# A change to a kernel

A Trainium2 kernel in raw Bass. Each change is traced through the code before it is run; then its result is given, and at the end why.

## The inputs

From the reference program:

~~~python
kernel_name = 'mk_recurrent_d1_jaxref_r8_3ba1ff'
~~~

The reference program's inputs, by name, type and shape:

~~~text
L0_attn_hidden_states: float32 [16, 256, 128]
L0_attn_w_dec_attn: float32 [128, 128]
L0_attn_w_out: float32 [128, 256]
L0_attn_b_out: float32 [128]
L0_ffn_wqkv: float32 [2, 128, 1536]
L0_ffn_q_scale: float32 [2, 64]
L0_ffn_k_scale: float32 [2, 64]
L0_ffn_wo: float32 [2, 512, 128]
L0_ffn_ln_g: float32 [2, 128]
L0_ffn_ln_b: float32 [2, 128]
L0_ffn_w1: float32 [2, 128, 682]
L0_ffn_b1: float32 [2, 682]
L0_ffn_w2: float32 [2, 341, 128]
L0_ffn_b2: float32 [2, 128]
~~~

## The kernel

This version passes the check below. Parts that the changes do not touch are left out, as marked.

~~~python
import numpy as np
import concourse.bass as bass
from concourse import mybir
from contextlib import ExitStack
F32 = mybir.dt.float32
BF16 = mybir.dt.bfloat16
ALU = mybir.AluOpType
ACT = mybir.ActivationFunctionType
AXX = mybir.AxisListType.X
P = 128
BATCH = 16
SEQ = 256
TPS = SEQ // P
NT = BATCH * TPS
D = 128
HALF = D // 2
LAYERS = 2
HEADS = 8
DH = 64
# ... lines 20 to 22 left out
HID = int(D * 4 * 2 / 3)
HC = 114
NHC = 3
HSIZE = [HC, HC, HID - 2 * HC]
EPS = 1e-5
MASKED = -(2.0 ** 126)
QK_SCALE = 8.0
def program(nc, x, w_dec, w_outT, b_out, wqkv, qk_scale, wo, ln_gb, w1, b1, w2, b2,
            rope, masks, identity, out):
    with ExitStack() as ctx:
        def sb(name, shape, dt=F32):
            return ctx.enter_context(nc.sbuf_tensor(name, shape, dt))
        def sem(name):
            return ctx.enter_context(nc.semaphore(name))
        x_in = sb("x_in", [P, NT, D])
        x_res = sb("x_res", [P, NT, D])
        s_all = sb("s_all", [P, NT, D])
        h_shift = sb("h_shift", [P, NT, HALF])
        ident = sb("ident", [P, P])
        ident_bf = sb("ident_bf", [P, P], BF16)
        mask_f32 = sb("mask_f32", [P, 2 * 4 * P + 3 * P])
        mask_sb = sb("mask_sb", [P, 2 * 4 * P + 3 * P], BF16)
        win_mask = [mask_sb[:, t * 4 * P:(t + 1) * 4 * P] for t in range(TPS)]
        dec_mask = mask_sb[:, 8 * P:11 * P]
        rope_sb = sb("rope_sb", [P, 4, TPS, DH])
        rope_l = sb("rope_l", [P, 4, TPS, DH])
        qk_scale_sb = sb("qk_scale_sb", [P, LAYERS, 4, DH])
        w_dec_sb = sb("w_dec_sb", [P, D])
        w_out_sb = sb("w_out_sb", [P, 2, D])
        b_out_sb = sb("b_out_sb", [P, D])
        wqkv_sb = sb("wqkv_sb", [P, LAYERS, 3 * INNER])
        wo_sb = sb("wo_sb", [P, LAYERS, NCH, D])
# ... lines 55 to 59 left out
        w2_sb = sb("w2_sb", [HC, LAYERS, NHC, D])
        b2_sb = sb("b2_sb", [P, LAYERS, D])
        minus_half = sb("minus_half", [P, 2 * HEADS])
        stats = sb("stats", [P, TPS, 12])
        mean_var = sb("mean_var", [P, TPS, 2])
# ... lines 65 to 71 stand in the diff
        d_rden = sb("d_rden", [P, TPS])
        dp = sb("dp", [P, 3 * P])
        dpT = sb("dpT", [P, 3 * P])
        dctx = sb("dctx", [P, TPS, D])
        dctxT = sb("dctxT", [P, SEQ])
        x_stage = sb("x_stage", [P, TPS, D])
        hT = sb("hT", [P, SEQ + 1])
# ... lines 79 to 90 left out
        kT = sb("kT", [P, NCH, SEQ])
# ... lines 92 to 97 left out
        rden = sb("rden", [P, 2, 4])
        pT = sb("pT", [P, 2, 4 * P])
        o_sb = sb("o_sb", [P, INNER])
        oT = sb("oT", [P, NCH, P])
        hn = sb("hn", [P, TPS, D])
# ... lines 103 to 117 stand in the diff
        rstd_made = sem("rstd_made")
        xn_ready = sem("xn_ready")
        xn_saved = sem("xn_saved")
        xnT_ready = sem("xnT_ready")
# ... lines 122 to 129 stand in the diff
        drden_ready = sem("drden_ready")
        dpT_ready = sem("dpT_ready")
        dpT_copied = sem("dpT_copied")
        dctx_ready = sem("dctx_ready")
        dctx_scaled = sem("dctx_scaled")
        dctxT_ready = sem("dctxT_ready")
        dctxT_copied = sem("dctxT_copied")
        dout_ready = sem("dout_ready")
        tanh_done = sem("tanh_done")
# ... lines 139 to 158 left out
        v_copied = sem("v_copied")
# ... lines 160 to 176 left out
        hnT_ready = sem("hnT_ready")
        hnT_copied = sem("hnT_copied")
        up_ready = sem("up_ready")
        gelu_ready = sem("gelu_ready")
        hid_ready = sem("hid_ready")
# ... lines 182 to 191 stand in the diff
            return buf[:, bass.ds(TPS * s, TPS), :]
        def heads(ap):
            return ap.rearrange("p (h e) -> p h e", e=DH)
        def later(count):
            return not (isinstance(count, int) and count == 0)
        def swapped(ap):
            return ap.rearrange("p (h k e) -> p h k e", k=2, e=DH // 2)[:, :, ::-1, :]
        def table(i, t):
            return rope_l[:, i, t, :].unsqueeze(1).broadcast_to([P, HEADS, DH])
# ... lines 201 to 206 stand in the diff
            turn(-1, 1, {1, 2, 3, 4})
            with engine.Fori(0, BATCH - TPS) as s:
                for t in range(TPS):
                    turn(s, t, {0, 1, 2, 3, 4})
            turn(BATCH - 2, 0, {0, 1, 2, 3})
# ... lines 212 to 224 stand in the diff
            ]
            assert len(loads) == N_CONST
            for dst, src in loads:
                sp.dma_start(dst, src).then_inc(const_loaded, 16)
            with sp.Fori(0, LAYERS) as l:
                sp.wait_ge(seq_done, l * BATCH + BATCH)
                sp.dma_start(w1_sb[:], w1[bass.ds(l, 1)].rearrange("a p f -> (a p) f")).then_inc(w1_loaded, 16)
                with sp.Fori(0, BATCH) as s:
                    m = l * BATCH + s
                    sp.wait_ge(shifted, m * 32 + 32)
                    sp.wait_ge(x_done, m * TPS + TPS)
                    sp.dma_start(h_shift[1:P, bass.ds(TPS * s, TPS), :],
# ... lines 237 to 258 stand in the diff
                    pool.wait_ge(p_ready, 2 * n - 2)
                pool.tensor_tensor(rnorm[:, t, :], ssq_c[:], minus_half[:], ALU.pow).then_inc(rnorm_ready, 1)
            def q_sum(n, first):
                pool.wait_ge(qab_ready, n + 1)
                if not first:
                    pool.wait_ge(qT_ready, n)
                pool.tensor_tensor(qrot[:], qa[:], qb[:], ALU.add).then_inc(qrot_ready, 1)
            def k_sum(n, first):
                pool.wait_ge(kab_ready, n + 1)
                if not first:
                    pool.wait_ge(kT_ready, n)
                pool.tensor_tensor(krot[:], ka[:], kb[:], ALU.add).then_inc(krot_ready, 1)
            with pool.Fori(0, LAYERS) as l:
                n0 = l * NT
                pool.wait_ge(seq_done, l * BATCH + BATCH)
                def turn(s, t, steps):
                    n = n0 + TPS * s + t
                    if 2 in steps:
                        inverse_norms(t, n + 2, first=0 not in steps)
                        k_sum(n + 2, first=1 not in steps)
                    if 3 in steps:
                        q_sum(n + 3, first=2 not in steps)
                pipeline(pool, turn)
                with pool.Fori(0, BATCH) as s:
                    m = l * BATCH + s
                    inverse_std(m + BATCH)
                    pool.wait_ge(hn_ready, m + 1)
# ... lines 286 to 326 stand in the diff
            def token_shift(t, n):
                act.wait_ge(xT_ready, n + 1)
                act.activation(hT[0:HALF, t * P:(t + 1) * P], B[0][0:HALF, 0:P], ACT.Copy)
                act.activation(hT[HALF:P, t * P + 1:(t + 1) * P + 1], B[0][HALF:P, 0:P],
                               ACT.Copy).then_inc(hT_ready, 1)
            def squares(n, i, first):
                if not first:
# ... lines 334 to 336 left out
            def values(t, n, first, vmid_count):
                act.wait_ge(v_ready, n + 1)
                if not first:
# ... lines 340 to 342 left out
                act.activation(v_sb[:, t, :], B[2], ACT.Copy).then_inc(v_copied, 1)
            def q_transposed(n):
                act.wait_ge(qT_ready, n + 1)
                act.activation(qT[:].rearrange("p c n -> p (c n)"), B[6], ACT.Copy).then_inc(qT_copied, 1)
            def k_transposed(t, n):
                act.wait_ge(kT_ready, n + 1)
                act.activation(kT[:, :, t * P:(t + 1) * P], B[5].rearrange("p (c n) -> p c n", c=NCH),
                               ACT.Copy).then_inc(kT_copied, 1)
            def exps(t, n, e):
                act.wait_ge(nbias_ready, 2 * n + e + 1)
                for j in range(4):
                    h = 2 * j + e
                    ins = act.activation(prob[:, e, j * P:(j + 1) * P], B[3 + e][:, j * P:(j + 1) * P], ACT.Exp,
                                         bias=nbias[:, e, j:j + 1], scale=rnorm[:, t, h:h + 1],
                                         accum_out=den[:, e, j:j + 1])
                ins.then_inc(p_ready, 1)
            with act.Fori(0, LAYERS) as l:
                n0 = l * NT
                act.wait_ge(xn_saved, BATCH)
                act.wait_ge(seq_done, l * BATCH + BATCH)
                act.activation(x_stage[:], x_res[:, 0:TPS, :], ACT.Copy).then_inc(x_staged, TPS)
                def turn(s, t, steps):
                    n = n0 + TPS * s + t
                    u = 1 - t
                    if 0 in steps:
                        act.wait_ge(pTo_ready, n + 1)
                        act.activation(pT[:, 1, :], B[2], ACT.Copy).then_inc(pTo_copied, 1)
                    if 1 in steps:
                        exps(u, n + 1, 0)
                    if 3 in steps:
                        token_shift(u, n + 3)
                    if 1 in steps:
                        exps(u, n + 1, 1)
                    if 3 in steps:
                        squares(n + 3, 0, first=2 not in steps)
                    if 0 in steps:
                        act.wait_ge(oT_ready, n + 1)
                        act.activation(oT[:].rearrange("p c n -> p (c n)"), B[5], ACT.Copy).then_inc(oT_copied, 1)
                    if 3 in steps:
                        squares(n + 3, 1, first=2 not in steps)
                    if 2 in steps:
                        q_transposed(n + 2)
                        values(t, n + 2, first=0 not in steps, vmid_count=l * BATCH + s + 1)
                        k_transposed(t, n + 2)
                    if 4 in steps:
                        stage(s + 2, t, n + 4)
                pipeline(act, turn)
                def gelus(m):
                    for j in range(NHC):
                        act.wait_ge(up_ready, m * NHC + j + 1)
                        H = HSIZE[j]
                        act.activation(gl[0:H, j, :], B[j][0:H, SEQ:2 * SEQ], ACT.Gelu,
                                       bias=b1_l[0:H, NHC + j:NHC + j + 1]).then_inc(gelu_ready, 1)
                gelus(l * BATCH)
                with act.Fori(1, BATCH) as s:
# ... lines 398 to 419 stand in the diff
                for t in range(TPS):
                    ins = dve.bn_aggr(mean_var[:, t, :], stats[:, t, 0:6])
# ... lines 422 to 482 stand in the diff
                    dve.wait_ge(rnorm_ready, n)
                dve.tensor_reduce(ssq[:], sq[:], AXX, ALU.add).then_inc(ssq_summed, 1)
                dve.wait_ge(ssq_summed, n + 1)
                dve.tensor_scalar(ssq_c[:], ssq[:], 1e-24, None, ALU.max).then_inc(ssq_ready, 1)
            def rope_q(t, n, first):
                dve.wait_ge(sq_ready, 2 * n + 1)
                if not first:
                    dve.wait_ge(qrot_ready, n)
                dve.tensor_tensor(heads(qa[:]), heads(B[0]), table(0, t), ALU.mult)
                dve.tensor_tensor(qb[:].rearrange("p (h k e) -> p h k e", k=2, e=DH // 2), swapped(B[0]),
                                  table2(1, t), ALU.mult).then_inc(qab_ready, 1)
            def normed_k(t, n):
                dve.wait_ge(rnorm_ready, n + 1)
                dve.wait_ge(k_ready, n + 1)
                dve.tensor_tensor(heads(khat[:]), heads(B[1]),
                                  rnorm[:, t, HEADS:2 * HEADS].unsqueeze(2).broadcast_to([P, HEADS, DH]),
                                  ALU.mult).then_inc(khat_ready, 1)
            def rope_k(t, n, first):
                dve.wait_ge(khat_ready, n + 1)
                if not first:
                    dve.wait_ge(krot_ready, n)
                dve.tensor_tensor(heads(ka[:]), heads(khat[:]), table(2, t), ALU.mult)
                dve.tensor_tensor(kb[:].rearrange("p (h k e) -> p h k e", k=2, e=DH // 2), swapped(khat[:]),
                                  table2(3, t), ALU.mult).then_inc(kab_ready, 1)
            def middle_values(n):
                dve.wait_ge(v_copied, n + 1)
                dve.tensor_copy(v_mid[0:WIN, :], v_sb[0:WIN, 1, :])
                dve.tensor_copy(v_mid[WIN:P, :], v_sb[WIN:P, 0, :]).then_inc(vmid_ready, 1)
            def maxima(t, n, e):
# ... lines 512 to 515 left out
                dve.scalar_tensor_tensor(out=nbias[:, e, :], in0=smax[:, e, :], scalar=-1.0,
                                         in1=rnorm[:, t, e:HEADS:2], op0=ALU.mult,
                                         op1=ALU.mult).then_inc(nbias_ready, 1)
            with dve.Fori(0, LAYERS) as l:
                n0 = l * NT
                dve.wait_ge(seq_done, l * BATCH + BATCH)
                for i in range(4):
                    dve.tensor_tensor(rope_l[:, i], rope_sb[:, i],
                                            qk_scale_sb[:, bass.ds(l, 1), i, :].broadcast_to([P, TPS, DH]), ALU.mult)
# ... lines 525 to 527 left out
                def turn(s, t, steps):
                    n = n0 + TPS * s + t
                    u = 1 - t
                    if 0 in steps:
                        dve.wait_ge(p_ready, 2 * n + 2)
                        dve.reciprocal(rden[:], den[:]).then_inc(rden_ready, 1)
                        dve.wait_ge(pTe_ready, n + 1)
                        dve.tensor_copy(pT[:, 0, :], B[6]).then_inc(pTe_copied, 1)
                    if 1 in steps:
                        if t == 0:
                            middle_values(n + 1)
                        maxima(u, n + 1, 0)
                    if 2 in steps:
                        normed_k(t, n + 2)
                    if 1 in steps:
                        maxima(u, n + 1, 1)
                    if 0 in steps:
                        dve.wait_ge(rden_ready, n + 1)
                        dve.wait_ge(o_ready, n + 1)
                        dve.tensor_tensor(o_sb[:].rearrange("p (j e d) -> p j e d", e=2, d=DH),
                                          B[7].rearrange("p (j e d) -> p j e d", e=2, d=DH),
                                          rden[:].rearrange("p e j -> p j e").unsqueeze(3).broadcast_to([P, 4, 2, DH]),
                                          ALU.mult).then_inc(o_scaled, 1)
                    if 2 in steps:
                        rope_k(t, n + 2, first=1 not in steps)
                    if 3 in steps:
                        rope_q(u, n + 3, first=2 not in steps)
                        sums(n + 3, first=2 not in steps)
                    if 0 in steps:
                        dve.wait_ge(y_ready, n + 1)
                        xt = tile(x_res, TPS * s + t)
                        dve.tensor_tensor(xt, B[7][:, 0:D], xt, ALU.add).then_inc(x_done, 1)
                pipeline(dve, turn)
                def norm(s, m):
                    dve.wait_ge(shifted, 32 * m + 64)
                    dve.wait_ge(x_done, TPS * m + TPS)
                    for t in range(TPS):
                        dve.bn_stats(stats[:, t, 0:6], x_res[:, bass.ds(TPS * s + t, 1), 0:HALF].rearrange("p a d -> p (a d)"))
# ... lines 566 to 571 left out
                    dve.tensor_scalar(var_eps[:], mean_var[:, :, 1], EPS, None, ALU.add).then_inc(var_made, 1)
                def norm_apply(s, m, first=False):
                    dve.wait_ge(rstd_made, BATCH + m + 1)
                    if not first:
                        dve.wait_ge(hnT_ready, m)
                    for t in range(TPS):
                        norm_scale(hn[:, t, 0:HALF],
                                   x_res[:, bass.ds(TPS * s + t, 1), 0:HALF].rearrange("p a d -> p (a d)"), t)
                        norm_scale(hn[:, t, HALF:D], tile(h_shift, TPS * s + t), t, hn_ready if t == TPS - 1 else None)
                def normed(m):
                    dve.wait_ge(hnT_ready, m + 1)
                    dve.tensor_scalar(hnT[:], B[6][:, 0:SEQ], ln_l[:, 0:1], ln_l[:, 1:2], ALU.mult,
                                      ALU.add).then_inc(hnT_copied, 1)
                def hidden(m):
                    for j in range(NHC):
                        H = HSIZE[j]
                        dve.wait_ge(gelu_ready, m * NHC + j + 1)
                        dve.scalar_tensor_tensor(out=hidT[0:H, j, :], in0=B[j][0:H, 0:SEQ],
                                                 scalar=b1_l[0:H, j:j + 1],
                                                 in1=gl[0:H, j, :], op0=ALU.add, op1=ALU.mult).then_inc(hid_ready, 1)
                def added(s, m):
                    dve.wait_ge(b2_added, m + 1)
                    dve.wait_ge(down_ready, m + 1)
                    xp = pair(x_res, s)
                    dve.tensor_tensor(xp, psum[:, 3:5, 0:D], xp, ALU.add).then_inc(seq_done, 1)
                norm(0, l * BATCH)
                norm_apply(0, l * BATCH, first=True)
                norm(1, l * BATCH + 1)
                normed(l * BATCH)
                def turn(s, ahead):
                    m = l * BATCH + s
                    if ahead > 0:
                        norm_apply(s + 1, m + 1)
                    hidden(m)
                    if ahead > 0:
                        normed(m + 1)
                    if ahead > 1:
                        norm(s + 2, m + 2)
                    added(s, m)
                with dve.Fori(0, BATCH - 2) as s:
# ... lines 612 to 694 stand in the diff
                    pe.wait_ge(qab_ready, n)
                    pe.wait_ge(sq_ready, 2 * n - 1)
                pe.transpose(B[0][:, 0:P], x_stage[:, t, :], ident[:]).then_inc(xT_ready, 1)
            def project(l, t, i, ready):
# ... lines 699 to 701 left out
            def transpose4(bank, src, inc):
                for c in range(4):
                    ins = pe.transpose(bank[:, c * P:(c + 1) * P], src[:, c * P:(c + 1) * P], ident[:])
                ins.then_inc(inc, 1)
            def scores(t, n, e):
# ... lines 707 to 710 left out
                pe.matmul(S, ident_bf[:], win_mask[t], start=True, stop=False, skip_group_check=True)
                for j in range(4):
                    o = slice(j * P, (j + 1) * P)
                    if t == 0:
                        ins = pe.matmul(S[:, o], qT[r, j, :], kT[r, j, 0:P], start=False, stop=j == 3,
                                        skip_group_check=True)
                    else:
                        pe.matmul(S[0:WIN, o].rearrange("p (w k) -> p w k", w=2), qT[r, j, 0:WIN],
                                  kT[r, j, :].rearrange("p (w k) -> p w k", k=WIN)[:, 2:0:-1, :], start=False,
                                  stop=j == 3, skip_group_check=True)
                        ins = pe.matmul(S[WIN:P, o], qT[r, j, WIN:P], kT[r, j, P:2 * P], start=False, stop=j == 3,
                                        skip_group_check=True)
                ins.then_inc(s_ready, 1)
            def apply_values(t, n, s_count):
                pe.wait_ge(v_copied, n + 1)
# ... lines 726 to 736 left out
            def output(l, n):
                pe.wait_ge(oT_copied, n + 1)
                for c in range(NCH):
                    ins = pe.matmul(B[7][:, 0:D], oT[:, c, :],
# ... lines 741 to 743 left out
            with pe.Fori(0, LAYERS) as l:
                n0 = l * NT
                pe.wait_ge(seq_done, l * BATCH + BATCH)
                def turn(s, t, steps):
                    n = n0 + TPS * s + t
                    u = 1 - t
# ... lines 750 to 758 stand in the diff
                        scores(u, n + 1, 0)
                    if 2 in steps:
                        if 0 in steps:
                            pe.wait_ge(pTo_copied, n + 1)
                        elif 1 in steps:
                            pe.wait_ge(v_copied, n + 2)
                        project(l, t, 2, v_ready)
                    if 3 in steps:
                        x_transpose(u, n + 3, first=2 not in steps)
                    if 1 in steps:
                        scores(u, n + 1, 1)
                    if 0 in steps:
                        apply_values(t, n, l * BATCH + s + 1)
                    if 3 in steps:
                        pe.wait_ge(hT_ready, n + 4)
                        project(l, u, 0, q_ready)
                    if 0 in steps:
                        pe.wait_ge(o_scaled, n + 1)
                        transpose4(B[5], o_sb, oT_ready)
                    if 3 in steps:
                        if 2 in steps:
                            pe.wait_ge(khat_ready, n + 3)
                        project(l, u, 1, k_ready)
                    if 2 in steps:
                        pe.wait_ge(qrot_ready, n + 3)
                        transpose4(B[6], qrot, qT_ready)
                    if 0 in steps:
                        output(l, n)
                    if 2 in steps:
                        pe.wait_ge(krot_ready, n + 3)
                        transpose4(B[5], krot, kT_ready)
                pipeline(pe, turn)
                def hn_transpose(m):
                    pe.wait_ge(hn_ready, m + 1)
                    for t in range(TPS):
                        ins = pe.transpose(B[6][:, t * P:(t + 1) * P], hn[:, t, :], ident[:])
                    ins.then_inc(hnT_ready, 1)
                def up(m):
                    pe.wait_ge(hnT_copied, m + 1)
                    for j in range(NHC):
                        H = HSIZE[j]
                        pe.matmul(B[j][0:H, SEQ:2 * SEQ], w1_sb[:, HID + j * HC:HID + j * HC + H], hnT[:], start=True,
                                  stop=True)
                        pe.matmul(B[j][0:H, 0:SEQ], w1_sb[:, j * HC:j * HC + H], hnT[:], start=True,
                                  stop=True).then_inc(up_ready, 1)
                def down(m):
                    pe.wait_ge(seq_done, BATCH + m)
                    for j in range(NHC):
                        H = HSIZE[j]
                        pe.wait_ge(hid_ready, m * NHC + j + 1)
                        for t in range(TPS):
                            ins = pe.matmul(B[3 + t][:, 0:D], hidT[0:H, j, t * P:(t + 1) * P],
# ... lines 811 to 814 left out
                pe.wait_ge(x_done, n0 + NT)
# ... lines 816 to 822 left out
def constants():
    a, b = np.arange(WIN)[:, None], np.arange(WIN)[None, :]
    causal, band, none = b <= a, b >= a, np.zeros((WIN, WIN), bool)
    first = np.block([[causal, none], [band, causal]])
# ... lines 827 to 831 left out
    masks = np.where(seen, 0.0, MASKED).astype(np.float32)
# ... lines 833 to 844 left out
    rope = tables.reshape(4, TPS, P, DH).transpose(2, 0, 1, 3)
    return (np.ascontiguousarray(rope, dtype=np.float32), np.ascontiguousarray(masks),
            np.eye(P, dtype=np.float32))
def kernel(**inputs):
# ... lines 849 to 856 left out
    rope, masks, identity = constants()
# ... lines 858 to 881 left out
~~~

## The check

Each version is built for the chip and then run in the instruction-level simulator with its race detector on. The run must end, and the outputs must be finite and agree with the reference within bounds. A version can fail by a data race, a semaphore race, a deadlock, NaN or inf, wrong values, a read of memory that it has not written, or a refusal by the build. The simulator fills memory that was never written with NaN and refuses most reads of bytes that still belong to an earlier tile.

## Change 1, to the kernel above

~~~diff
--- before.py
+++ after.py
@@ -65,7 +65,7 @@
         var_eps = sb("var_eps", [P, TPS])
         rstd = sb("rstd", [P, TPS])
         xn = sb("xn", [P, TPS, D])
-        xnT = sb("xnT", [P, SEQ])
+        xnT = sb("xnT", [P, 2, SEQ])
         dq = sb("dq", [P, SEQ])
         d_nmax = sb("d_nmax", [P, TPS])
         d_den = sb("d_den", [P, TPS])
@@ -103,15 +103,16 @@
         hnT = sb("hnT", [P, SEQ])
         gl = sb("gl", [HC, NHC, SEQ])
         hidT = sb("hidT", [HC, NHC, SEQ])
-        gate = sb("gate", [P, 2, 4 * D])
-        fin = sb("fin", [P, 2, 4 * D])
+        gate = sb("gate", [P, NT // 4, 4 * D])
         psum = ctx.enter_context(nc.psum_tensor("psum", [P, 8, 512], F32))
         B = [psum[:, i, :] for i in range(8)]
         seq_done = sem("seq_done")
-        x_loaded = sem("x_loaded")
+        x_loaded = [sem(f"x_loaded{i}") for i in range(3)]
+        dec_loaded = sem("dec_loaded")
         const_loaded = sem("const_loaded")
         w1_loaded = sem("w1_loaded")
-        const_made = sem("const_made")
+        half_made = sem("half_made")
+        masks_made = sem("masks_made")
         shifted = sem("shifted")
         aggregated = sem("aggregated")
         var_made = sem("var_made")
@@ -122,8 +123,6 @@
         xnT_copied = sem("xnT_copied")
         dq_ready = sem("dq_ready")
         dq_copied = sem("dq_copied")
-        u_ready = sem("u_ready")
-        u_saved = sem("u_saved")
         ds_ready = sem("ds_ready")
         dmax_ready = sem("dmax_ready")
         dp_ready = sem("dp_ready")
@@ -182,10 +181,15 @@
         b2_added = sem("b2_added")
         down_ready = sem("down_ready")
         silu_ready = sem("silu_ready")
-        gated = sem("gated")
-        fin_ready = sem("fin_ready")
-        stored = [sem(f"stored{i}") for i in range(2)]
-        N_CONST = 15
+        pool_gated = sem("pool_gated")
+        dve_gated = sem("dve_gated")
+        pool_done = sem("pool_done")
+        dve_done = sem("dve_done")
+        stored = sem("stored")
+        N_DEC = 5
+        N_CONST = 11
+        CHUNKS = [(0, 1), (1, 4), (4, BATCH)]
+        DVE_CHUNKS = [0, 1, 3, 4, 6, 7]
         def tile(buf, n):
             return buf[:, bass.ds(n, 1), :].rearrange("p a d -> p (a d)")
         def pair(buf, s):
@@ -201,6 +205,16 @@
         def table2(i, t):
             return rope_l[:, i, t, :].rearrange("p (k e) -> p k e", k=2).unsqueeze(1).broadcast_to(
                 [P, HEADS, 2, DH // 2])
+        def dec_pipeline(engine, turn):
+            def peeled(s):
+                turn(s, s % 2, {k for k in range(-1, 5) if 0 <= s + k < BATCH})
+            for s in range(-4, 2):
+                peeled(s)
+            with engine.Fori(1, BATCH // 2 - 2) as i:
+                for parity in range(2):
+                    turn(2 * i + parity, parity, {-1, 0, 1, 2, 3, 4})
+            for s in range(BATCH - 4, BATCH + 1):
+                peeled(s)
         def pipeline(engine, turn):
             turn(-2, 1, {3})
             turn(-1, 0, {2, 3, 4})
@@ -212,13 +226,36 @@
             turn(BATCH - 2, 1, {0, 1, 2})
             turn(BATCH - 1, 0, {0, 1})
             turn(BATCH - 1, 1, {0})
+        def four(buf, c):
+            return buf[:, 4 * c:4 * c + 4, :].rearrange("p n d -> p (n d)")
+        def final(engine, chunks, gated, done):
+            engine.wait_ge(tanh_done, BATCH)
+            for c, before in zip(chunks + [None], [None] + chunks):
+                if c is not None:
+                    engine.wait_ge(silu_ready, c + 1)
+                    engine.tensor_tensor(gate[:, c, :], gate[:, c, :], four(s_all, c),
+                                         ALU.mult).then_inc(gated, 1)
+                if before is not None:
+                    engine.wait_ge(gated, chunks.index(before) + 1)
+                    engine.tensor_tensor(gate[:, before, :], gate[:, before, :], four(x_in, before),
+                                         ALU.add).then_inc(done, 1)
         block = ctx.enter_context(nc.Block())
         @block.sync
         def _(sp):
-            sp.dma_start(x_in[:], x.rearrange("(n p) d -> p n d", p=P)).then_inc(x_loaded, 16)
+            def load_x(i):
+                a, b = CHUNKS[i]
+                sp.dma_start(x_in[:, a * TPS:b * TPS, :],
+                             x.rearrange("(n p) d -> p n d", p=P)[:, a * TPS:b * TPS, :]).then_inc(x_loaded[i], 16)
+            load_x(0)
+            dec_loads = [(ident[:], identity), (w_dec_sb[:], w_dec), (mask_f32[:, 8 * P:], masks[:, 8 * P:]),
+                         (w_out_sb[:], w_outT), (b_out_sb[:], b_out.partition_broadcast(P))]
+            assert len(dec_loads) == N_DEC
+            for dst, src in dec_loads:
+                sp.dma_start(dst, src).then_inc(dec_loaded, 16)
+            load_x(1)
+            load_x(2)
             loads = [
-                (ident[:], identity), (mask_f32[:], masks), (rope_sb[:], rope), (w_dec_sb[:], w_dec),
-                (w_out_sb[:], w_outT), (b_out_sb[:], b_out.partition_broadcast(P)),
+                (mask_f32[:, 0:8 * P], masks[:, 0:8 * P]), (rope_sb[:], rope),
                 (qk_scale_sb[:], qk_scale.partition_broadcast(P)),
                 (wqkv_sb[:, 0, :], wqkv[0]), (wqkv_sb[:, 1, :], wqkv[1]), (wo_sb[:, 0], wo[0]), (wo_sb[:, 1], wo[1]),
                 (ln_sb[:], ln_gb), (b1_sb[:], b1), (w2_sb[:], w2), (b2_sb[:], b2.partition_broadcast(P)),
@@ -237,22 +274,31 @@
                                  x_res[0:P - 1, bass.ds(TPS * s, TPS), HALF:D]).then_inc(shifted, 16)
                     sp.dma_start(h_shift[0:1, bass.ds(TPS * s + 1, 1), :],
                                  x_res[P - 1:P, bass.ds(TPS * s, 1), HALF:D]).then_inc(shifted, 16)
+            by_dve = by_pool = 0
             for c in range(NT // 4):
-                sp.wait_ge(fin_ready, c + 1)
+                if c in DVE_CHUNKS:
+                    by_dve += 1
+                    sp.wait_ge(dve_done, by_dve)
+                else:
+                    by_pool += 1
+                    sp.wait_ge(pool_done, by_pool)
                 sp.dma_start(out.rearrange("(n p) d -> p n d", p=P)[:, 4 * c:4 * c + 4, :],
-                             fin[:, c % 2, :].rearrange("p (n d) -> p n d", n=4)).then_inc(stored[c % 2], 16)
-            for i in range(2):
-                sp.wait_ge(stored[i], 16 * (NT // 8))
+                             gate[:, c, :].rearrange("p (n d) -> p n d", n=4)).then_inc(stored, 16)
+            sp.wait_ge(stored, 16 * (NT // 4))
         @block.gpsimd
         def _(pool):
-            pool.wait_ge(const_made, 3)
+            pool.wait_ge(half_made, 1)
             def inverse_std(i):
                 pool.wait_ge(var_made, i + 1)
                 pool.tensor_tensor(rstd[:], var_eps[:], minus_half[:, 0:TPS], ALU.pow).then_inc(rstd_made, 1)
-            with pool.Fori(0, BATCH) as s:
-                inverse_std(s)
-                pool.wait_ge(xn_ready, s + 1)
-                pool.tensor_copy(pair(x_res, s), xn[:]).then_inc(xn_saved, 1)
+            def dec_turn(s, parity, steps):
+                if 3 in steps:
+                    pool.wait_ge(xn_ready, s + 4)
+                    pool.tensor_copy(pair(x_res, s + 3), xn[:]).then_inc(xn_saved, 1)
+                if 4 in steps:
+                    inverse_std(s + 4)
+            dec_pipeline(pool, dec_turn)
+            pool.wait_ge(const_loaded, 16 * N_CONST)
             def inverse_norms(t, n, first):
                 pool.wait_ge(ssq_ready, n + 1)
                 if not first:
@@ -286,41 +332,39 @@
                     pool.tensor_tensor(pair(x_res, s), pair(x_res, s),
                                        b2_sb[:, bass.ds(l, 1), :].broadcast_to([P, TPS, D]),
                                        ALU.add).then_inc(b2_added, 1)
-            for c in range(NT // 4):
-                g = gate[:, c % 2, :]
-                pool.wait_ge(tanh_done, BATCH)
-                pool.wait_ge(silu_ready, c + 1)
-                pool.tensor_tensor(g, g, s_all[:, 4 * c:4 * c + 4, :].rearrange("p n d -> p (n d)"),
-                                   ALU.mult).then_inc(gated, 1)
+            final(pool, [c for c in range(NT // 4) if c not in DVE_CHUNKS],
+                  pool_gated, pool_done)
         @block.scalar
         def _(act):
+            act.wait_ge(dec_loaded, 16 * N_DEC)
+            act.activation(mask_sb[:, 8 * P:], mask_f32[:, 8 * P:], ACT.Copy)
+            act.activation(ident_bf[:], ident[:], ACT.Copy).then_inc(masks_made, 1)
+            def dec_turn(s, parity, steps):
+                if 2 in steps:
+                    act.wait_ge(xnT_ready, s + 3)
+                    act.activation(xnT[:, parity, :], B[0][:, 0:SEQ], ACT.Copy).then_inc(xnT_copied, 1)
+                if 0 in steps:
+                    act.wait_ge(dpT_ready, s + 1)
+                    act.activation(dpT[:], B[3][:, 0:3 * P], ACT.Copy).then_inc(dpT_copied, 1)
+                if -1 in steps:
+                    act.wait_ge(seq_done, s)
+                    act.activation(pair(s_all, s - 1), pair(s_all, s - 1), ACT.Tanh).then_inc(tanh_done, 1)
+                if 1 in steps:
+                    act.wait_ge(dmax_ready, s + 2)
+                    for t in range(TPS):
+                        a, b = t * P, t * P + (t + 1) * P
+                        ins = act.activation(dp[:, a:b], B[2][:, a:b], ACT.Exp, bias=d_nmax[:, t:t + 1],
+                                             accum_out=d_den[:, t:t + 1])
+                    ins.then_inc(dp_ready, 1)
+                if 2 in steps:
+                    act.wait_ge(dq_ready, s + 3)
+                    act.activation(dq[:], B[1][:, 0:SEQ], ACT.Copy).then_inc(dq_copied, 1)
+                if 0 in steps:
+                    act.wait_ge(dctxT_ready, s + 1)
+                    act.activation(dctxT[:], B[5][:, 0:SEQ], ACT.Copy).then_inc(dctxT_copied, 1)
+            dec_pipeline(act, dec_turn)
             act.wait_ge(const_loaded, 16 * N_CONST)
-            act.activation(mask_sb[:], mask_f32[:], ACT.Copy)
-            act.activation(ident_bf[:], ident[:], ACT.Copy).then_inc(const_made, 1)
-            def dec_transposed(s):
-                act.wait_ge(xnT_ready, s + 1)
-                act.activation(xnT[:], B[0][:, 0:SEQ], ACT.Copy).then_inc(xnT_copied, 1)
-                act.wait_ge(dq_ready, s + 1)
-                act.activation(dq[:], B[1][:, 0:SEQ], ACT.Copy).then_inc(dq_copied, 1)
-            def dec_exp(s):
-                act.wait_ge(dmax_ready, s + 1)
-                for t in range(TPS):
-                    a, b = t * P, t * P + (t + 1) * P
-                    ins = act.activation(dp[:, a:b], B[2][:, a:b], ACT.Exp, bias=d_nmax[:, t:t + 1],
-                                         accum_out=d_den[:, t:t + 1])
-                ins.then_inc(dp_ready, 1)
-            def dec_rest(s):
-                act.wait_ge(dctxT_ready, s + 1)
-                act.activation(dctxT[:], B[5][:, 0:SEQ], ACT.Copy).then_inc(dctxT_copied, 1)
-                act.wait_ge(seq_done, s + 1)
-                act.activation(pair(s_all, s), pair(s_all, s), ACT.Tanh).then_inc(tanh_done, 1)
-            dec_transposed(0)
-            with act.Fori(0, BATCH - 1) as s:
-                dec_exp(s)
-                dec_transposed(s + 1)
-                dec_rest(s)
-            dec_exp(BATCH - 1)
-            dec_rest(BATCH - 1)
+            act.activation(mask_sb[:, 0:8 * P], mask_f32[:, 0:8 * P], ACT.Copy).then_inc(masks_made, 1)
             def stage(s, t, n):
                 act.wait_ge(xT_ready, n - TPS + 1)
                 act.activation(x_stage[:, t, :], tile(x_res, TPS * s + t), ACT.Copy).then_inc(x_staged, 1)
@@ -398,22 +442,21 @@
                     gelus(l * BATCH + s)
             act.wait_ge(seq_done, (LAYERS + 1) * BATCH)
             for c in range(NT // 4):
-                if c >= 2:
-                    act.wait_ge(fin_ready, c - 1)
-                act.activation(gate[:, c % 2, :], x_res[:, 4 * c:4 * c + 4, :].rearrange("p n d -> p (n d)"),
+                act.activation(gate[:, c, :], x_res[:, 4 * c:4 * c + 4, :].rearrange("p n d -> p (n d)"),
                                ACT.Silu).then_inc(silu_ready, 1)
         @block.vector
         def _(dve):
             dve.memset(hT[HALF:P, 0:1], 0.0)
+            dve.memset(minus_half[:], -0.5).then_inc(half_made, 1)
             dve.memset(h_shift[0:1, :, :], 0.0).then_inc(shifted, 32)
-            dve.memset(minus_half[:], -0.5).then_inc(const_made, 2)
-            dve.wait_ge(x_loaded, 16)
-            dve.wait_ge(const_loaded, 16 * N_CONST)
             def norm_scale(dst, src, t, inc=None):
                 ins = dve.tensor_scalar(dst, src, mean_var[:, t, 0:1], rstd[:, t:t + 1], ALU.subtract, ALU.mult)
                 if inc is not None:
                     ins.then_inc(inc, 1)
             def dec_stats(s):
+                for i, (begin, _) in enumerate(CHUNKS):
+                    if isinstance(s, int) and s == begin:
+                        dve.wait_ge(x_loaded[i], 16)
                 for t in range(TPS):
                     ins = dve.bn_stats(stats[:, t, 0:6], tile(x_in, TPS * s + t))
                 dve.drain()
@@ -422,61 +465,48 @@
                 ins.then_inc(aggregated, 1)
                 dve.wait_ge(aggregated, s + 1)
                 dve.tensor_scalar(var_eps[:], mean_var[:, :, 1], EPS, None, ALU.add).then_inc(var_made, 1)
-            def dec_norm(s):
+            def dec_norm(s, first):
                 dve.wait_ge(rstd_made, s + 1)
-                if later(s):
+                if not first:
                     dve.wait_ge(xnT_ready, s)
                     dve.wait_ge(xn_saved, s)
                 norm_scale(xn[:, 0, :], tile(x_in, TPS * s), 0)
                 norm_scale(xn[:, 1, :], tile(x_in, TPS * s + 1), 1, xn_ready)
-            def dec_saves(s):
-                dve.wait_ge(u_ready, s + 1)
-                dve.tensor_tensor(pair(s_all, s), B[6][:, 0:SEQ].rearrange("p (t d) -> p t d", t=TPS),
-                                  b_out_sb[:].unsqueeze(1).broadcast_to([P, TPS, D]), ALU.add).then_inc(u_saved, 1)
             def dec_max(s):
                 dve.wait_ge(ds_ready, s + 1)
                 for t in range(TPS):
                     a, b = t * P, t * P + (t + 1) * P
                     ins = dve.tensor_reduce(d_nmax[:, t:t + 1], B[2][:, a:b], AXX, ALU.max, negate=True)
                 ins.then_inc(dmax_ready, 1)
-            def dec_rest(s, ahead):
-                dve.wait_ge(dp_ready, s + 1)
-                dve.reciprocal(d_rden[:], d_den[:]).then_inc(drden_ready, 1)
-                dve.wait_ge(dpT_ready, s + 1)
-                dve.tensor_copy(dpT[:], B[3][:, 0:3 * P]).then_inc(dpT_copied, 1)
-                dve.wait_ge(drden_ready, s + 1)
-                dve.wait_ge(dctx_ready, s + 1)
-                for t in range(TPS):
-                    ins = dve.tensor_scalar(dctx[:, t, :], B[4][:, t * D:(t + 1) * D], d_rden[:, t:t + 1], None,
-                                            ALU.mult)
-                ins.then_inc(dctx_scaled, 1)
-                if ahead:
-                    dec_saves(s + 1)
-            def dec_out(s):
-                dve.wait_ge(u_saved, s + 1)
-                dve.wait_ge(dout_ready, s + 1)
-                dve.tensor_tensor(pair(s_all, s), B[7][:, 0:SEQ].rearrange("p (t d) -> p t d", t=TPS), pair(s_all, s),
-                                  ALU.add).then_inc(seq_done, 1)
-            dec_stats(0)
-            dec_norm(0)
-            dec_stats(1)
-            dec_saves(0)
-            dec_max(0)
-            dec_norm(1)
-            dec_stats(2)
-            def dec_turn(s, ahead):
-                dec_rest(s, ahead)
-                if ahead:
+            def dec_turn(s, parity, steps):
+                if 0 in steps:
+                    if -1 in steps:
+                        dve.wait_ge(dctx_scaled, s)
+                    dve.wait_ge(dp_ready, s + 1)
+                    dve.reciprocal(d_rden[:], d_den[:]).then_inc(drden_ready, 1)
+                if -1 in steps:
+                    if 4 in steps and isinstance(s, int):
+                        dve.wait_ge(dec_loaded, 16 * N_DEC)
+                    dve.wait_ge(dout_ready, s)
+                    dve.tensor_tensor(pair(s_all, s - 1),
+                                      B[7 - parity][:, 0:SEQ].rearrange("p (t d) -> p t d", t=TPS),
+                                      b_out_sb[:].unsqueeze(1).broadcast_to([P, TPS, D]),
+                                      ALU.add).then_inc(seq_done, 1)
+                if 1 in steps:
                     dec_max(s + 1)
-                dec_out(s)
-                if ahead > 1:
-                    dec_norm(s + 2)
-                if ahead > 2:
-                    dec_stats(s + 3)
-            with dve.Fori(0, BATCH - 3) as s:
-                dec_turn(s, 3)
-            for s in range(BATCH - 3, BATCH):
-                dec_turn(s, BATCH - 1 - s)
+                if 0 in steps:
+                    dve.wait_ge(drden_ready, s + 1)
+                    dve.wait_ge(dctx_ready, s + 1)
+                    for t in range(TPS):
+                        ins = dve.tensor_scalar(dctx[:, t, :], B[4][:, t * D:(t + 1) * D], d_rden[:, t:t + 1], None,
+                                                ALU.mult)
+                    ins.then_inc(dctx_scaled, 1)
+                if 3 in steps:
+                    dec_norm(s + 3, first=2 not in steps)
+                if 4 in steps:
+                    dec_stats(s + 4)
+            dec_pipeline(dve, dec_turn)
+            dve.wait_ge(const_loaded, 16 * N_CONST)
             def sums(n, first):
                 dve.wait_ge(sq_ready, 2 * n + 2)
                 if not first:
@@ -612,83 +642,62 @@
                     turn(s, 2)
                 turn(BATCH - 2, 1)
                 turn(BATCH - 1, 0)
-            for c in range(NT // 4):
-                dve.wait_ge(gated, c + 1)
-                if c >= 2:
-                    dve.wait_ge(stored[c % 2], 16 * (c // 2))
-                dve.tensor_tensor(fin[:, c % 2, :], gate[:, c % 2, :],
-                                  x_in[:, 4 * c:4 * c + 4, :].rearrange("p n d -> p (n d)"),
-                                  ALU.add).then_inc(fin_ready, 1)
+            final(dve, DVE_CHUNKS, dve_gated, dve_done)
         @block.tensor
         def _(pe):
+            pe.wait_ge(dec_loaded, 16 * N_DEC)
+            def dec_turn(s, parity, steps):
+                if 2 in steps:
+                    pe.wait_ge(xn_ready, s + 3)
+                    for t in range(TPS):
+                        ins = pe.transpose(B[0][:, t * P:(t + 1) * P], xn[:, t, :], ident[:])
+                    ins.then_inc(xnT_ready, 1)
+                if 0 in steps:
+                    pe.wait_ge(dp_ready, s + 1)
+                    for c in range(3):
+                        ins = pe.transpose(B[3][:, c * P:(c + 1) * P], dp[:, c * P:(c + 1) * P], ident[:])
+                    ins.then_inc(dpT_ready, 1)
+                if -1 in steps:
+                    pe.wait_ge(dctxT_copied, s)
+                    for t in range(TPS):
+                        ins = pe.matmul(B[7 - parity][:, t * D:(t + 1) * D], dctxT[:, t * P:(t + 1) * P],
+                                        w_out_sb[:, 1, :], start=False, stop=True, skip_group_check=True)
+                    ins.then_inc(dout_ready, 1)
+                if 1 in steps:
+                    if 0 not in steps:
+                        pe.wait_ge(masks_made, 1)
+                    pe.wait_ge(dq_copied, s + 2)
+                    pe.matmul(B[2][:, 0:3 * P], ident_bf[:], dec_mask, start=True, stop=False, skip_group_check=True)
+                    for t in range(TPS):
+                        a, b = t * P, t * P + (t + 1) * P
+                        ins = pe.matmul(B[2][:, a:b], dq[:, t * P:(t + 1) * P], xnT[:, 1 - parity, 0:(t + 1) * P],
+                                        start=False, stop=t == TPS - 1, skip_group_check=True)
+                    ins.then_inc(ds_ready, 1)
+                if 0 in steps:
+                    pe.wait_ge(dpT_copied, s + 1)
+                    pe.wait_ge(xn_saved, s + 1)
+                    pe.matmul(B[4][:, 0:D], dpT[:, 0:P], tile(x_res, TPS * s), start=True, stop=True)
+                    pe.matmul(B[4][:, D:2 * D], dpT[:, P:2 * P], tile(x_res, TPS * s), start=True, stop=False)
+                    pe.matmul(B[4][:, D:2 * D], dpT[:, 2 * P:3 * P], tile(x_res, TPS * s + 1), start=False,
+                              stop=True).then_inc(dctx_ready, 1)
+                if 2 in steps:
+                    pe.wait_ge(xnT_copied, s + 3)
+                    pe.matmul(B[1][:, 0:SEQ], w_dec_sb[:], xnT[:, parity, :], start=True,
+                              stop=True).then_inc(dq_ready, 1)
+                if 1 in steps:
+                    if -1 in steps:
+                        pe.wait_ge(seq_done, s)
+                    for t in range(TPS):
+                        pe.matmul(B[7 - parity][:, t * D:(t + 1) * D], xnT[:, 1 - parity, t * P:(t + 1) * P],
+                                  w_out_sb[:, 0, :], start=t == 0, stop=False, skip_group_check=True)
+                if 0 in steps:
+                    pe.wait_ge(dctx_scaled, s + 1)
+                    for t in range(TPS):
+                        ins = pe.transpose(B[5][:, t * P:(t + 1) * P], dctx[:, t, :], ident[:])
+                    ins.then_inc(dctxT_ready, 1)
+            dec_pipeline(pe, dec_turn)
             pe.wait_ge(const_loaded, 16 * N_CONST)
-            pe.wait_ge(const_made, 3)
-            def dec_transpose(s):
-                pe.wait_ge(xn_ready, s + 1)
-                for t in range(TPS):
-                    ins = pe.transpose(B[0][:, t * P:(t + 1) * P], xn[:, t, :], ident[:])
-                ins.then_inc(xnT_ready, 1)
-            def dec_project(s):
-                pe.wait_ge(xnT_copied, s + 1)
-                pe.matmul(B[1][:, 0:SEQ], w_dec_sb[:], xnT[:], start=True, stop=True).then_inc(dq_ready, 1)
-                if later(s):
-                    pe.wait_ge(u_saved, s)
-                for t in range(TPS):
-                    ins = pe.matmul(B[6][:, t * D:(t + 1) * D], xnT[:, t * P:(t + 1) * P], w_out_sb[:, 0, :],
-                                    start=True, stop=True)
-                ins.then_inc(u_ready, 1)
-            def dec_scores(s):
-                pe.wait_ge(dq_copied, s + 1)
-                if later(s):
-                    pe.wait_ge(dp_ready, s)
-                pe.matmul(B[2][:, 0:3 * P], ident_bf[:], dec_mask, start=True, stop=False, skip_group_check=True)
-                for t in range(TPS):
-                    a, b = t * P, t * P + (t + 1) * P
-                    ins = pe.matmul(B[2][:, a:b], dq[:, t * P:(t + 1) * P], xnT[:, 0:(t + 1) * P], start=False,
-                                    stop=t == TPS - 1, skip_group_check=True)
-                ins.then_inc(ds_ready, 1)
-            def dec_p_transpose(s):
-                pe.wait_ge(dp_ready, s + 1)
-                for c in range(3):
-                    ins = pe.transpose(B[3][:, c * P:(c + 1) * P], dp[:, c * P:(c + 1) * P], ident[:])
-                ins.then_inc(dpT_ready, 1)
-            def dec_context(s):
-                pe.wait_ge(dpT_copied, s + 1)
-                pe.wait_ge(xn_saved, s + 1)
-                pe.matmul(B[4][:, 0:D], dpT[:, 0:P], tile(x_res, TPS * s), start=True, stop=True)
-                pe.matmul(B[4][:, D:2 * D], dpT[:, P:2 * P], tile(x_res, TPS * s), start=True, stop=False)
-                pe.matmul(B[4][:, D:2 * D], dpT[:, 2 * P:3 * P], tile(x_res, TPS * s + 1), start=False,
-                          stop=True).then_inc(dctx_ready, 1)
-            def dec_c_transpose(s):
-                pe.wait_ge(dctx_scaled, s + 1)
-                for t in range(TPS):
-                    ins = pe.transpose(B[5][:, t * P:(t + 1) * P], dctx[:, t, :], ident[:])
-                ins.then_inc(dctxT_ready, 1)
-            def dec_output(s):
-                pe.wait_ge(dctxT_copied, s + 1)
-                if later(s):
-                    pe.wait_ge(seq_done, s)
-                for t in range(TPS):
-                    ins = pe.matmul(B[7][:, t * D:(t + 1) * D], dctxT[:, t * P:(t + 1) * P], w_out_sb[:, 1, :],
-                                    start=True, stop=True)
-                ins.then_inc(dout_ready, 1)
-            dec_transpose(0)
-            dec_project(0)
-            dec_scores(0)
-            def dec_turn(s, last):
-                if not last:
-                    dec_transpose(s + 1)
-                dec_p_transpose(s)
-                if not last:
-                    dec_project(s + 1)
-                dec_context(s)
-                if not last:
-                    dec_scores(s + 1)
-                dec_c_transpose(s)
-                dec_output(s)
-            with pe.Fori(0, BATCH - 1) as s:
-                dec_turn(s, False)
-            dec_turn(BATCH - 1, True)
+            pe.wait_ge(masks_made, 2)
             def x_transpose(t, n, first):
                 pe.wait_ge(x_staged, n + 1)
                 if not first:
@@ -750,9 +759,10 @@
                     if 0 in steps:
                         if 1 in steps:
                             pe.wait_ge(qT_copied, n + 2)
-                            pe.wait_ge(v_copied, n + 2)
                         pe.wait_ge(p_ready, 2 * n + 1)
                         transpose4(B[6], prob[:, 0, :], pTe_ready)
+                        if 1 in steps:
+                            pe.wait_ge(v_copied, n + 2)
                         pe.wait_ge(p_ready, 2 * n + 2)
                         transpose4(B[2], prob[:, 1, :], pTo_ready)
                     if 1 in steps:
~~~

### Trace

1. Inventory, in diff order.
   - xnT becomes [P,2,SEQ]. gate grows to eight chunks and fin goes.
   - x_loaded becomes three semaphores. dec_loaded, half_made, masks_made, and pool/dve gated and done are new. u_ready, u_saved and const_made go, and stored is single. N_DEC=5, N_CONST=11.
   - `dec_pipeline`, `four` and `final` are new. Loads are split, and stores read gate.
   - Pool, ACT, DVE and PE decoder phases become skewed turns. B[6]/B[7] alternate for u plus output.
   - ACT converts the masks in two parts. The tail is split between Pool and DVE.
   - PE's `v_copied` wait moves below the B[6] transpose.

2. Trip coverage. Peeled s=-4..1, Fori i=1..5 gives s=2..11, then s=12..16. Step k handles item s+k. Stats run for item 0 at s=-4 and for item 15 at s=11. Step -1 handles item 0 at s=1 and item 15 at s=16. Every step covers 16 items once, and Python gives -3%2=1, so parities are consistent.

3. Loads. The old 15 entries minus six plus two give 11, and dec_loads has 5. ACT and PE wait `16 * N_DEC` at once. DVE first reads b_out_sb at s=1, where 4 and -1 are both in steps and s is an int, so it waits. Items 0, 1 and 4 start the chunks, with stats at s=-4, -3 and 0. All are peeled ints, so all three x_loaded waits are emitted. Each partial count is waited only at its full total, as the Trainium skill's DMA page asks.

4. Removed const_made. Who orders minus_half? DVE raises half_made and Pool waits for it. Who orders the hT column memset before PE reads it? PE later waits `seq_done`, raised by DVE after that memset on a FIFO queue. dec_mask and ident_bf: PE waits `masks_made` 1 at s=-1 (step 1 present, 0 absent). The window masks wait for 2. Pool, DVE, PE and ACT each wait const_loaded before the layers.

5. Statistics and xn. At s=-3 DVE norms item 0 after rstd_made 1, then stats for item 1 overwrite var_eps, whose Pool read is finished by that same wait. Pool rewrites rstd only after var_made 2, which follows the norm. At s=-2 norm(1) waits xnT_ready 1 and xn_saved 1, so both readers of xn are done. A middle trip s=6 norms item 9 with waits of 9 and 9, which match.

6. xnT double buffer. At turn s ACT writes buffer s%2 for item s+2. Could PE still read item s there? Its scores and u matmuls were in turn s-1, before the transpose that raises `xnT_ready` s+3. The Trainium skill's TensorE page states matmuls complete in program order, so this is closed. B[0]'s previous copy was awaited as `xnT_copied` s+2 one turn earlier.

7. Single buffers.
   - dq and B[1]: PE waits dq_copied s+2 and runs scores before the new dq matmul.
   - B[2]: dp_ready s+1 precedes the new mask matmul. ACT exp waits dmax_ready, so DVE and ACT do not share the bank at once.
   - dp is rewritten after dmax_ready s+2, which follows PE's transposes of item s.
   - d_den is rewritten after DVE's reciprocal, and d_nmax after dp_ready s+1.
   - d_rden is rewritten after `dctx_scaled` s.
   - B[3], B[4] and B[5] are guarded by the previous turn's dpT_copied, dctx_scaled and dctxT_copied. dpT and dctxT consumers precede the new transposes on PE.

8. Output banks. Item j gets u at turn j-1 and output at turn j+1, both of the same parity: item 0 uses B[6] at s=-1 and s=1, item 1 uses B[7]. Is `start=t == 0` enough? By the Trainium skill's PSUM page the first matmul clears the bank's bits on all four written quadrants, so t=1 overwrites cleared columns and both halves end with bits set. The two start=False output matmuls then add. Nothing else starts in that bank between. Before the next u, PE waits `seq_done` s, which follows DVE's read of item s-1. At s=-1 and s=0 no reader exists. Adding b_out once keeps the sum that was two adds before.

9. Cycle search for turn s. PE needs xn_ready s+3, dp_ready s+1, dctxT_copied s and dq_copied s+2, all from turn s-1. Then ds_ready lets DVE raise dmax. dpT_copied comes from ACT after xnT_ready and dpT_ready, both already raised. seq_done s needs only dout_ready s. ACT's exp waits DVE's dmax, which waits PE's scores, issued before anything needing exp of s+1. dctx_scaled follows dctx_ready. No cycle. At s=16, PE waits dctxT_copied 16, raised at ACT's s=15, and DVE raises seq_done 16.

10. Handover. PE enters layer 0 having waited dp_ready, dctx_scaled, dctxT_copied, dq_copied and seq_done at 16, so all banks are free. DVE itself only waited xn_saved 15. Is x_res pair 15 exposed? DVE touches it after y_ready from PE, which waited xn_saved 16. ACT waits `xn_saved` BATCH.

11. Tail. ACT writes gate chunk c once. Pool takes 2 and 5, DVE takes 0, 1, 3, 4, 6, 7. Each engine waits tanh_done 16 and silu_ready c+1, multiplies in place, waits its own gated count, then adds x_in. No chunk has two writers after Silu. The store counts are dve 1..6 and pool 1..2, matching the increments. Eight stores give 128, the value of the final wait. Pool's x_in read is ordered through DVE's loaded waits and seq_done. All operands are SBUF, legal for Pool.

12. Moved wait. B[2] held v, and v_copied n+2 still precedes its overwrite. B[6] keeps qT_copied n+2. Scores still come after v_copied. The guards inside lines 707-710 and 726-736 are left out.

13. Space. gate+fin go from 8 to 16 KiB and xnT adds 1. A rough total of the visible and implied buffers is near 175 KiB, well under about 208.

14. Symbolic indices such as TPS*(2*i+parity-1) use the same multiply and subtract forms as the existing offsets and wait counts.

15. Weighing. No race, cycle or missing writer was found. The riskiest new access is the split accumulation in B[7 - parity] across two turns, closed by `pe.wait_ge(seq_done, s)` and `start=t == 0`. The forecast is a pass, with residual doubt on builder details.

Verdict before the run: it passes the check (chance of passing: 88 in 100).

### Result

The version passed the check.

## Why change 1 passed

A near version failed with a data race:

~~~text
RaceCondition: Single-core race (core 0)
WRITE(d_rden) without proper synchronization with prior op READ(d_rden) which is DVE instruction #191, but this WRITE is only synchronized with DVE instructions through #190.
Prior Instruction I-1104 : DVE TensorScalarPtr wait:S[dctx_ready]>=13 out=[dt.float32@dctx_set:[[256, 128], [1, 128]]] in=[dt.float32@psum_set+2048:[[4096, 128], [1, 128]], dt.float32@d_rden_set:[[2, 128], [1, 1]]] op0=AluOpType.mult reverse0=False op1=AluOpType.bypass reverse1=False apply_transpose=False is_tensor_scalar_addr=False is_scalar_tensor_tensor=False is_tensor_tensor_scan=False negate_second_output=False 
[cut]
~~~

From that version to this one (the hunks that bear on the fault; 5 others are left out):

~~~diff
--- before.py
+++ after.py
@@ -473,4 +481,6 @@
             def dec_turn(s, parity, steps):
                 if 0 in steps:
+                    if -1 in steps:
+                        dve.wait_ge(dctx_scaled, s)
                     dve.wait_ge(dp_ready, s + 1)
                     dve.reciprocal(d_rden[:], d_den[:]).then_inc(drden_ready, 1)
~~~

The easiest place to break was the reuse of `d_rden` at the end of the decoder. At `s=12` the scaling of item 12 reads it behind `dctx_ready` 13. At `s=13` the reciprocal overwrites it.

Without `dve.wait_ge(dctx_scaled, s)`, the reciprocal waits only for `dp_ready` 14. That count goes back through ACT to `dmax_ready` 14, which `dec_max` raised before the scaling in turn 12. This likely explains coverage through #190 but not #191, the t=0 read. The message prints the reader in full. The writer is likely the reciprocal of turn 13.

Turns up to 11 also run `dec_stats`, whose `dve.drain()` follows the scaling. Step 4 ends there, so turn 12 has no such drain. The old kernel waited on `dout_ready` in `dec_out` before the next reciprocal, and that count depends on `dctx_scaled`. The new order puts the reciprocal ahead of that wait. The added wait demands `dctx_scaled` 13 at `s=13`.

The deciding rule comes from the message: between two DVE instructions like these, a write must be synchronized with an earlier read even on the same engine. The Trainium skill's VectorE page measures stale same-engine read-after-write, not this write-after-read. Harm on the chip is unclear and not run.

The trace in hindsight. The forecast was right. Step 7 decided it: "d_rden is rewritten after `dctx_scaled` s" names the guard whose absence failed. It did not show why the final turns depend on it: the last `dec_stats` is at s=11.

Step 9 is false in "seq_done s needs only dout_ready s". On DVE's queue, for s=1 to 15, `dctx_scaled` s and `dp_ready` s+1 come first, and `dec_loaded` 80 at s=1. All of these can be met, so no cycle follows.

Step 12 leaves the guards inside `scores` and `apply_values` to lines left out. Step 13's total near 175 KiB is a guess, though its growth of 8 plus 1 KiB recounts. Step 14 assumes builder behaviour. The pass settles the space and index doubts for this build.

To carry over. When a software-pipelined rewrite moves a write to a single buffer ahead of a wait that used to follow its last read, trace the peeled final turns separately. A drain or wait in a stage that has already ended no longer orders that write.
